# A change to a kernel

A Trainium2 kernel in raw Bass. Each change is traced through the code before it is run; then its result is given, and at the end why.

## The inputs

From the reference program:

~~~python
kernel_name = 'mk_adaln_d1_jaxref_r2_370ba4'
~~~

The reference program's inputs, by name, type and shape:

~~~text
L0_attn_x: float32 [8, 2048, 512]
L0_attn_time_decay: float32 [512]
L0_attn_time_first: float32 [512]
L0_attn_Wk: float32 [512, 512]
L0_attn_Wv: float32 [512, 512]
L0_attn_Wr: float32 [512, 512]
L0_attn_Wo: float32 [512, 512]
L0_attn_ln_gamma: float32 [512]
L0_attn_ln_beta: float32 [512]
L0_ffn_router_w0: float32 [512, 32]
L0_ffn_wg0: float32 [32, 512, 256]
L0_ffn_wu0: float32 [32, 512, 256]
L0_ffn_wd0: float32 [32, 256, 512]
L0_ffn_router_w1: float32 [512, 32]
L0_ffn_wg1: float32 [32, 512, 256]
L0_ffn_wu1: float32 [32, 512, 256]
L0_ffn_wd1: float32 [32, 256, 512]
L0_c: float32 [8, 512]
L0_wmod: float32 [512, 3072]
~~~

## The kernel

This version passes the check below. Parts that the changes do not touch are left out, as marked.

~~~python
from contextlib import ExitStack
import concourse.bass as bass
import concourse.mybir as mybir
P = 128
F32 = mybir.dt.float32
F32R = mybir.dt.float32r
BF16 = mybir.dt.bfloat16
U32 = mybir.dt.uint32
ALU = mybir.AluOpType
ACT = mybir.ActivationFunctionType
AX_X = mybir.AxisListType.X
EPS = 1e-5
TT = 512
TJ = TT // P
BANK = 512
NBANK = 8
CA1, SA, CB1, SB, GA, GBH = range(6)
PROJ = ((0, 1, 2), (8, 9, 10), (11, 12, 13), (18, 20, 21))
OUTP, RANK, BACKT, LOGIT, FRONTT = 3, 7, 14, 19, 22
GROUPS = 26
def wait(eng, sem, value):
    if isinstance(value, int) and value <= 0:
        return
    eng.wait_ge(sem, value)
def gate(eng, *waits):
    waits = [(sem, value if isinstance(value, int) else eng.to_reg(value)) for sem, value in waits]
    if not isinstance(waits[0][1], int):
        eng.wait_ge(waits[0][0], 1)
    for sem, value in waits:
        wait(eng, sem, value)
def cnt(b, s, per, k):
    if isinstance(b, int):
        return (4 * b + s) * per + k
    return b * (4 * per) + (s * per + k)
def dcnt(b, s, k=1):
    q = 16 * k
# ... lines 37 to 64 stand in the diff
    KC = C // P
    STEPS = N // TT
    SPB = T // TT
    G, E = 2, rw.shape[1] // 2
    GE = G * E
    H = 256
    WROW = KC * 2 * H + (H // P) * C
    ROWS = GE * N // P
    TILES = 2 * N // P + E
# ... lines 74 to 80 stand in the diff
    list_d = nc.dram_tensor("list_d", ((ROWS + 1) * P, 2), F32, kind="Internal").ap()
    wsp_d = nc.dram_tensor("wsp_d", (GE * P, 2 * WROW), F32, kind="Internal").ap()
    with ExitStack() as whole:
        ident = whole.enter_context(nc.sbuf_tensor("ident", [P, P], F32))
        ps = whole.enter_context(nc.psum_tensor("ps", [P, NBANK, BANK], F32))
# ... lines 86 to 90 left out
def stage_a(nc, L):
    B, KC, GE, E, G, C = L["B"], L["KC"], L["GE"], L["E"], L["G"], L["C"]
    N, wex, out = L["N"], L["wex"], L["out"]
    ps, ident, base, first_entry = L["ps"], L["ident"], L["base"], L["first_entry"]
    xf, mod_d, h2g_d, list_d, wsp_d = L["xf"], L["mod_d"], L["h2g_d"], L["list_d"], L["wsp_d"]
    ROWS = L["ROWS"]
    R = TJ * G
    with ExitStack() as ctx:
        def sb(name, shape, dt=F32):
            return ctx.enter_context(nc.sbuf_tensor(name, shape, dt))
        def sem(name):
            return nc.alloc_semaphore(name)
        xin = sb("xin", [P, 4, TJ, C])
        hb = sb("hb", [P, TJ, C])
# ... lines 105 to 107 left out
        wTh = sb("wTh", [P, 3, KC, C], F32R)
        wTl = sb("wTl", [P, 3, KC, C], F32R)
        woh = sb("woh", [P, KC, C], F32R)
        wol = sb("wol", [P, KC, C], F32R)
# ... lines 112 to 117 left out
        kv = sb("kv", [P, TT])
        wk = sb("wk", [P, TT])
        aa = sb("aa", [P, 2, TT])
# ... lines 121 to 128 stand in the diff
        lgt = sb("lgt", [P, R, E])
        m8 = sb("m8", [P, R, 8])
        i8 = sb("i8", [P, R, 8], U32)
# ... lines 132 to 140 left out
        mod = sb("mod", [P, 5, C])
# ... lines 142 to 150 left out
        half = sb("half", [P, TJ])
        stf, mvf, vaf, rsf = sb("stf", [P, TJ, 6]), sb("mvf", [P, TJ, 2]), sb("vaf", [P, TJ]), sb("rsf", [P, TJ])
        nmg = sb("nmg", [P, TJ])
        stg, mvg, vag, rsg = sb("stg", [P, TJ, 6]), sb("mvg", [P, TJ, 2]), sb("vag", [P, TJ]), sb("rsg", [P, TJ])
        stb, mvb, vab, rsb = sb("stb", [P, TJ, 6]), sb("mvb", [P, TJ, 2]), sb("vab", [P, TJ]), sb("rsb", [P, TJ])
        setup(nc, L, locals())
        x_in = [sem(f"x_in{i}") for i in range(4)]
# ... lines 158 to 164 stand in the diff
        logit_done = sem("logit_done")
        frontT_done = sem("frontT_done")
        out_done = sem("out_done")
# ... lines 168 to 174 left out
        stg_hi = sem("stg_hi")
# ... lines 176 to 180 left out
        h_half, h_ready = sem("h_half"), sem("h_ready")
# ... lines 182 to 194 left out
        wo_scaled, stg_lo = sem("wo_scaled"), sem("stg_lo")
        def bank(s, q):
            return ps[:, (s * GROUPS + q) % NBANK, :]
# ... lines 198 to 202 left out
        def bank_free(pe, b, s, q):
            at = s * GROUPS + q - NBANK
            while isinstance(b, int) and at > -GROUPS and not worked(4 * b + at // GROUPS, at % GROUPS):
                at -= NBANK
            s0, q0 = at // GROUPS, at % GROUPS
# ... lines 208 to 223 left out
        def _(sp):
            def load_x(b, s):
                row = (b * (4 * TT) + s * TT) if s < 4 else ((b + 1) % B) * (4 * TT) + (s - 4) * TT
                gate(sp, (x1_out, cnt(b, s - 4, 16, 16)), (h2_half, cnt(b, s - 4, 4, 4)))
                sp.dma_start(xin[:, s % 4], xf[bass.ds(row, TT), :].rearrange("(j p) c -> p j c", p=P)
                             ).then_inc(x_in[s % 4], 16)
            def store_x1(b, s):
                wait(sp, x1_ready, cnt(b, s, 4, 4))
                row = b * (4 * TT) + s * TT
                sp.dma_start(out[bass.ds(row, TT), :].rearrange("(j p) c -> p j c", p=P), xin[:, s % 4]
                             ).then_inc(x1_out, 16)
            def store_h2(b, s):
                wait(sp, h2_ready, cnt(b, s, 4, 4))
                row = b * (4 * TT) + s * TT
                sp.dma_start(h2g_d[bass.ds(row, TT), 0:C].rearrange("(j p) c -> p j c", p=P), h2[:]
                             ).then_inc(h2_out, 16)
            def spread_gate(b):
                sp.dma_start(h2g_d[bass.ds(b * (4 * TT), 4 * TT), C:2 * C],
                             mod_d[bass.ds(b, 1), GBH * C:(GBH + 1) * C].to_broadcast([4 * TT, C])
                             ).then_inc(gb_out, 16)
            def load_mod(b, first, n, sem_):
                sp.dma_start(mod[:, first:first + n, :].rearrange("p r c -> p (r c)"),
# ... lines 246 to 299 stand in the diff
            load_mod(0, CA1, 2, modf_in)
            load_x(0, 1)
            load_mod(0, CB1, 2, modb_in)
            load_mod(0, GA, 1, ga_in)
            stage_in(0, 0)
            stage_in(0, 1)
            rows = list_d[0:ROWS * P, :].rearrange("(p a n) c -> p a (n c)", p=P, n=8 * P)
            pattern = h2T[:].rearrange("p k t -> p (k t)")
            sp.dma_start(rows, pattern.unsqueeze(1).to_broadcast([P, ROWS // (8 * P), 8 * P * 2])).then_inc(listed, 16)
# ... lines 309 to 311 left out
            for at in (N, N + P):
                for half in range(2):
                    sp.dma_start(h2g_d[at:at + P, half * C:(half + 1) * C], zero).then_inc(zeroed, 16)
                sp.dma_start(out[at:at + P, :], zero).then_inc(zeroed, 16)
# ... lines 316 to 320 left out
            store_x1(B, -1)
            store_h2(B, -1)
            stage_out(B - 1, JOBS - 1)
# ... lines 324 to 337 stand in the diff
                nc.tensor.matmul(o, lh, rh, start=first, stop=False)
                nc.tensor.matmul(o, lh, rl, start=False, stop=False)
                return nc.tensor.matmul(o, ll, rh, start=False, stop=last)
# ... lines 341 to 373 left out
                        last = nc.tensor.transpose(bank(s, FRONTT + k)[:, j * P:(j + 1) * P],
                                                   hb[:, j, k * P:(k + 1) * P], ident[:])
                    last.then_inc(frontT_done, 1)
# ... lines 377 to 383 stand in the diff
                    for k in range(KC):
                        last = split3(bank(s, OUTP + j), sTh[:, k, t], sTl[:, k, t],
                                      woh[:, k, :], wol[:, k, :], k == 0, k == KC - 1)
# ... lines 387 to 426 left out
        def _(act):
# ... lines 428 to 436 left out
                                     bias=bias[:, 2, dc:dc + 1]).then_inc(r_sig, 1)
            def hi(b, s, dc):
                act.wait_ge(s_ready, cnt(b, s, 4, dc + 1))
# ... lines 440 to 455 stand in the diff
                wait(act, w_ready, cnt(b, s - 1, 2, 2))
                nc.scalar.activation(e2[:], d2[:], ACT.Exp).then_inc(exped, 1)
                for r in range(R):
                    nc.scalar.activation(lgt[:, r, :], lgt[:, r, :], ACT.Exp, bias=nm[:, r:r + 1],
                                         accum_out=den[:, r:r + 1]).then_inc(exped, 1)
            def turned(b, s):
                for k in range(KC):
# ... lines 463 to 466 left out
                    nc.scalar.copy(h2T[:, k, :], bank(s, BACKT + k)).then_inc(h2T_copied, 1)
            def logits(b, s):
# ... lines 469 to 471 left out
                nc.scalar.copy(lgt[:].rearrange("p r e -> p (r e)"), bank(s, LOGIT)[:, 0:R * E]).then_inc(lg_copied, 1)
# ... lines 473 to 477 left out
            def front(b, s):
                for k in range(KC):
                    act.wait_ge(frontT_done, cnt(b, s + 1, 4, k + 1))
                    wait(act, proj_done, cnt(b, s, 12, 12))
# ... lines 482 to 513 stand in the diff
                step(0, s, True)
            with act.Fori(1, B) as b:
                for s in range(4):
                    step(b, s, False)
# ... lines 518 to 522 left out
        def _(pool):
            def rstd(var_sem, var, per_done, rs, done, b, s):
                pool.wait_ge(var_sem, cnt(b, s, 1, 1))
                wait(pool, per_done, cnt(b, s - 1, 4, 4))
                nc.gpsimd.tensor_tensor(rs[:], var[:], half[:], ALU.pow).then_inc(done, 1)
            def receive(b, s, dc):
                pool.wait_ge(wkv_ready, cnt(b, s, 4, dc + 1))
                pool.wait_ge(r_sig, cnt(b, s, 4, dc + 1))
# ... lines 531 to 550 stand in the diff
                nc.gpsimd.tensor_tensor(sTl[:, dc, :], sg[:, dc % 2, :], sTh[:, dc, :].bitcast(F32),
                                        ALU.subtract).then_inc(s_split, 1)
            def scatter(b, s, first, last):
                if first == 0:
                    if isinstance(b, int) and b == 0 and s == 0:
                        pool.wait_ge(listed, 32)
                    gate(pool, (slot_ready, cnt(b, s, 1, 1)), (w_ready, cnt(b, s, 2, 2)), (id_ready, cnt(b, s, 1, 1)))
                for i in range(first, last):
                    nc.gpsimd.indirect_dma_start(
                        out=list_d, out_offset=bass.IndirectOffsetOnAxis(ap=sidx[:, s % 2, i:i + 1], axis=0),
# ... lines 561 to 598 stand in the diff
                step(0, s, True)
            with pool.Fori(1, B) as b:
                for s in range(4):
                    step(b, s, False)
            rstd(b_var, vab, h2_ready, rsb, b_rstd, B, -1)
            scatter(B, -2, 0, 16)
            scatter(B, -1, 0, 16)
# ... lines 606 to 608 left out
        def _(dve):
            V = nc.vector
            def norm_front(b, s, part):
                u = s % 4
                if part == 0:
# ... lines 614 to 617 left out
                    for j in range(TJ):
                        gate(dve, (f_stats, cnt(b, s, 4, j + 1)),
# ... lines 620 to 624 left out
                elif part == 1:
                    if s % 4 == 0:
                        row = b + s // 4
                        dve.wait_ge(modf_in, 16 * (row + 1) if isinstance(b, int) else b * 16 + (s // 4 + 1) * 16)
                    wait(dve, frontT_done, cnt(b, s - 1, 4, 4))
                    for j in range(TJ):
                        V.scalar_tensor_tensor(out=hb[:, j, :], in0=xin[:, u, j, :], scalar=mvf[:, j, 0:1],
                                               in1=mod[:, CA1, :], op0=ALU.subtract, op1=ALU.mult).then_inc(h_half, 1)
                elif part == 2:
                    dve.wait_ge(f_rstd, cnt(b, s, 1, 1))
                    for j in range(TJ):
                        dve.wait_ge(h_half, cnt(b, s, 4, j + 1))
                        V.scalar_tensor_tensor(out=hb[:, j, :], in0=hb[:, j, :], scalar=rsf[:, j:j + 1],
                                               in1=mod[:, SA, :], op0=ALU.mult, op1=ALU.add).then_inc(h_ready, 1)
                    for j in range(TJ):
                        dve.wait_ge(h_ready, cnt(b, s, 4, j + 1))
                        wait(dve, g_aggr, cnt(b, s - 1, 4, 4))
                        V.bn_stats(stg[:, j, :], hb[:, j, :]).then_inc(g_stats, 1)
                    for j in range(TJ):
                        gate(dve, (g_stats, cnt(b, s, 4, j + 1)),
                             (g_var, cnt(b, s - 1, 1, 1)), (g_nm, cnt(b, s - 1, 1, 1)))
                        V.bn_aggr(mvg[:, j, :], stg[:, j, :]).then_inc(g_aggr, 1)
# ... lines 647 to 649 left out
                else:
                    dve.wait_ge(g_rstd, cnt(b, s, 1, 1))
                    wait(dve, z_ready, cnt(b, s - 1, 4, 4))
                    V.scalar_tensor_tensor(out=nmg[:], in0=mvg[:, :, 0], scalar=-1.0, in1=rsg[:],
                                           op0=ALU.mult, op1=ALU.mult).then_inc(g_nm, 1)
            def split_x(b, s):
                for k in range(KC):
                    dve.wait_ge(x_hi, cnt(b, s + 1, 4, k + 1))
                    V.tensor_tensor(xTl[:, k, :], bank(s, FRONTT + k), xTh[:, k, :].bitcast(F32),
                                    ALU.subtract).then_inc(x_split, 1)
            def chunk(b, s, dc):
# ... lines 661 to 664 left out
                V.scalar_tensor_tensor(out=kv[:], in0=bank(s, PROJ[dc][1]), scalar=bias[:, 1, dc:dc + 1],
                                       in1=kb[:], op0=ALU.add, op1=ALU.mult).then_inc(kv_ready, 1)
# ... lines 667 to 674 left out
                V.scalar_tensor_tensor(out=wk[:], in0=kv[:], scalar=gs[:, dc, s:s + 1],
                                       in1=pw[:, dc, :], op0=ALU.mult, op1=ALU.mult).then_inc(wk_ready, 1)
                dve.wait_ge(wk_ready, cnt(b, s, 4, dc + 1))
                dve.wait_ge(carry, cnt(b, s, 4, dc + 1))
                V.tensor_tensor_scan(cs[:, 1:TT + 1], ones[:, 0:1].to_broadcast([P, TT]), wk[:],
                                     cs[:, 0:1], ALU.mult, ALU.add).then_inc(scan, 1)
# ... lines 681 to 683 left out
                V.scalar_tensor_tensor(out=aa[:, u, :], in0=kv[:], scalar=tfc[:, dc:dc + 1],
                                       in1=cs[:, 0:TT], op0=ALU.mult, op1=ALU.add).then_inc(wkv_ready, 1)
            def residual(b, s):
# ... lines 687 to 694 left out
                for j in range(TJ):
                    gate(dve, (b_stats, cnt(b, s, 4, j + 1)),
# ... lines 697 to 701 left out
            def modulate(b, s):
# ... lines 703 to 706 left out
                for j in range(TJ):
                    V.scalar_tensor_tensor(out=h2[:, j, :], in0=xin[:, s % 4, j, :], scalar=mvb[:, j, 0:1],
                                           in1=mod[:, CB1, :], op0=ALU.subtract, op1=ALU.mult).then_inc(h2_half, 1)
                dve.wait_ge(b_rstd, cnt(b, s, 1, 1))
                for j in range(TJ):
                    dve.wait_ge(h2_half, cnt(b, s, 4, j + 1))
                    V.scalar_tensor_tensor(out=h2[:, j, :], in0=h2[:, j, :], scalar=rsb[:, j:j + 1],
                                           in1=mod[:, SB, :], op0=ALU.mult, op1=ALU.add).then_inc(h2_ready, 1)
            def topk(b, s):
                for r in range(R):
                    if r == 0:
                        gate(dve, (lg_copied, cnt(b, s, 1, 1)),
                             (top_idx, cnt(b, s - 1, 8, 8)), (top_kept, cnt(b, s - 1, 2, 2)))
                    V.max(m8[:, r, :], lgt[:, r, :]).then_inc(top_max, 1)
                for r in range(R):
                    gate(dve, (top_max, cnt(b, s, 8, r + 1)), (idx_f, cnt(b, s - 1, 1, 1)))
                    V.max_index(i8[:, r, :], m8[:, r, :], lgt[:, r, :]).then_inc(top_idx, 1)
                wait(dve, exped, cnt(b, s - 1, 9, 9))
                V.tensor_scalar(nm[:], m8[:, :, 0], -1.0, None, ALU.mult).then_inc(top_kept, 1)
                V.tensor_tensor(d2[:], m8[:, :, 1], m8[:, :, 0], ALU.subtract).then_inc(top_kept, 1)
# ... lines 727 to 733 left out
                V.tensor_tensor(hit[:], iota[:].unsqueeze(1).unsqueeze(1).to_broadcast([P, 2, R, E]),
                                ixf[:].rearrange("p r k -> p k r").unsqueeze(3).to_broadcast([P, 2, R, E]),
# ... lines 736 to 740 left out
            def place(b, s):
# ... lines 742 to 746 left out
                V.tensor_tensor(qq[:], o[:, 0:TJ * GE].rearrange("p (j e) -> p j e", j=TJ),
                                base[:].unsqueeze(1).to_broadcast([P, TJ, GE]), ALU.add).then_inc(rank_read, 1)
# ... lines 749 to 751 left out
                V.tensor_tensor(hit[:].rearrange("p k r e -> p k (r e)"), hit[:].rearrange("p k r e -> p k (r e)"),
                                qq[:].rearrange("p j e -> p (j e)").unsqueeze(1).to_broadcast([P, 2, R * E]),
                                ALU.mult).then_inc(at_hit, 1)
# ... lines 755 to 762 left out
                V.tensor_tensor(wv[:, :, 1], e2[:], wv[:, :, 0], ALU.mult).then_inc(w_ready, 1)
# ... lines 764 to 784 left out
            for part in range(4):
                norm_front(0, 0, part)
# ... lines 787 to 799 left out
def setup(nc, L, A):
    B, KC, C, E, GE = L["B"], L["KC"], L["C"], L["E"], L["GE"]
# ... lines 802 to 805 left out
     oneb, bias, tdc, tfc, gmc, btc, half, hit, h2T, pairs, mod, aa, sg) = (A[n] for n in names)
# ... lines 807 to 814 left out
    with ExitStack() as ctx:
        def sem(name):
            return nc.alloc_semaphore(name)
# ... lines 818 to 827 left out
        def _(sp):
            for i, t in enumerate((tdc, tfc, gmc, btc)):
                sp.dma_start(t[:], L["vec"][i]).then_inc(small_in, 16)
            sp.dma_start(aa[:, 0, 0:KC * B], L["cT"]).then_inc(small_in, 16)
            for w in range(3):
                sp.dma_start(raw[w], L["wkvr"][w].rearrange("(k p) d -> p k d", p=P)).then_inc(raw_in[w], 16)
# ... lines 834 to 838 left out
            sp.dma_start(rws[:], L["rw"].rearrange("(k p) e -> p k e", p=P)).then_inc(rw_in, 16)
            for i, r in enumerate(ORDER):
                sp.wait_ge(row_done, i + 1)
                sp.dma_start(L["mod_d"][:, r * C:(r + 1) * C], mrow[i]).then_inc(mod_out, 16)
# ... lines 843 to 870 left out
        def _(act):
# ... lines 872 to 875 left out
            for w in range(3):
                act.wait_ge(scaled, KC * (w + 1))
                nc.scalar.copy(wTh[:, w], raw[w]).then_inc(hi, 1)
        @block.tensor
        def _(pe):
            for w in range(3):
# ... lines 882 to 884 left out
                for dc in range(KC):
                    for k in range(KC):
                        at = w * KC + dc
                        last = nc.tensor.matmul(ps[:, 6, at:at + 1], raw[w][:, k, dc * P:(dc + 1) * P],
# ... lines 889 to 898 left out
        def _(dve):
# ... lines 900 to 906 left out
            V.tensor_tensor(csil, cin, csig, ALU.mult).then_inc(silu, 1)
            for w in range(3):
                dve.wait_ge(raw_in[w], 16)
                dve.wait_ge(biased, w + 1)
                for k in range(KC):
                    V.tensor_scalar(raw[w][:, k, :], raw[w][:, k, :], gmc[:, k:k + 1], None,
                                    ALU.mult).then_inc(scaled, 1)
            V.tensor_copy(bias[:].rearrange("p w k -> p (w k)"), ps[:, 6, 0:3 * KC])
            for w in range(3):
                dve.wait_ge(hi, w + 1)
                V.tensor_tensor(wTl[:, w], raw[w], wTh[:, w].bitcast(F32), ALU.subtract)
# ... lines 918 to 921 left out
            while m < TT:
                V.tensor_tensor(pw[:, :, m:2 * m], pw[:, :, 0:m], tdn.unsqueeze(2).to_broadcast([P, KC, m]),
                                ALU.mult).then_inc(chain, 1)
                n[0] += 1
                dve.wait_ge(chain, n[0])
                link(V.tensor_tensor(tdn, tdn, tdn, ALU.mult))
                m *= 2
            for i in range(3):
                link(V.tensor_tensor(gs[:, :, i + 1:i + 2], gs[:, :, i:i + 1], tdn.unsqueeze(2), ALU.mult))
            for i, r in enumerate(ORDER):
# ... lines 932 to 937 left out
                else:
                    sign, size = kv[0:B, :], wk[0:B, :]
                    link(V.tensor_scalar(size, p, -1.0, None, ALU.mult))
                    link(V.tensor_tensor(size, size, p, ALU.max))
                    link(V.tensor_scalar(size, size, 0.25, 0.5 if r == GBH else 1.0, ALU.max, ALU.mult))
                    link(V.tensor_scalar(sign, p, 0.0, 2.0, ALU.is_ge, ALU.mult))
                    V.scalar_tensor_tensor(out=mrow[i], in0=sign, scalar=-1.0, in1=size, op0=ALU.add,
                                           op1=ALU.mult).then_inc(row_done, 1)
                    dve.wait_ge(row_done, i + 1)
def stage_c(nc, L):
    KC, C, H, N, E, GE, G, B = L["KC"], L["C"], L["H"], L["N"], L["E"], L["GE"], L["G"], L["B"]
    ROWS, TILES, SLOTS, COLS = L["ROWS"], L["TILES"], L["SLOTS"], L["COLS"]
    ps, ident, base, first_entry = L["ps"], L["ident"], L["base"], L["first_entry"]
    h2g_d, list_d, wsp_d, wex, out = L["h2g_d"], L["list_d"], L["wsp_d"], L["wex"][1], L["out"]
# ... lines 952 to 954 left out
    RING = 8
    NIT = SLOTS // 8
    PER = TILES // W
    with ExitStack() as ctx:
        def sb(name, shape, dt=F32):
            return ctx.enter_context(nc.sbuf_tensor(f"c_{name}", shape, dt))
        def sem(name):
            return ctx.enter_context(nc.semaphore(f"c_{name}"))
# ... lines 963 to 979 left out
        over = sb("over", [P, COLS])
        row = sb("row", [P, COLS])
# ... lines 982 to 988 left out
        before = sb("before", [1, COLS * P])
        odd = sb("odd", [P, COLS * P])
        must = sb("must", [1, COLS * P], U32)
        wt = sb("wt", [P, W, 2 * KC * 2 * H + 2 * HC * C], F32R)
        xg = sb("xg", [P, RING, 2 * C])
# ... lines 994 to 999 left out
        yo = sb("yo", [P, 4, C])
        wc = sb("wc", [P, 4])
        stg = sb("stg", [P, 3, 1024])
        sgh = sb("sgh", [P, 3, 1024], F32R)
        numbered, chain, listed, l_in = sem("numbered"), sem("chain"), sem("listed"), sem("l_in")
        t_done, t_idx, t_ws, t_exp = sem("t_done"), sem("t_idx"), sem("t_ws"), sem("t_exp")
        w_gu, w_d = ([sem(f"{n}{u}") for u in range(W)] for n in ("w_gu", "w_d"))
        x_in = [sem(f"x_in{r}") for r in range(RING)]
        xT_done, gu_done, hT_done, y_done = sem("xT_done"), sem("gu_done"), sem("hT_done"), sem("y_done")
        x_hi, x_lo, silu, h_ready, h_hi, h_lo = (sem(n) for n in ("x_hi", "x_lo", "silu", "h_ready", "h_hi", "h_lo"))
        wc_ready, y_ready, added = sem("wc_ready"), sem("y_ready"), [sem("added0"), sem("added1")]
        t_max, t_must = sem("t_max"), sem("t_must")
        stg_hi, stg_lo = sem("stg_hi"), sem("stg_lo")
        stg_in, stg_out = ([sem(f"{n}{k}") for k in range(3)] for n in ("stg_in", "stg_out"))
# ... lines 1014 to 1017 left out
        def job(it, k, per=1):
# ... lines 1019 to 1021 left out
        def _(sp):
            def expert(n):
                return sp.value_load(eord[0:1, bass.ds(n, 1)], min_val=0, max_val=GE - 1)
            def weights(it, s):
# ... lines 1026 to 1028 left out
                loads = ((w_gu[u], gu_done, 0, GU), (w_d[u], y_done, GU, GU + 2 * HC * C))
                if isinstance(n, int) and n < W:
                    for sem_, _, a, z in loads:
                        sp.dma_start(wt[:, u, a:z].bitcast(F32), wsp_d[bass.ds(e * P, P), a:z]).then_inc(sem_, 16)
                    return
                for sem_, used, a, z in loads:
                    gate(sp, (used, cp(it, s - W)))
                    old = expert(n - W)
                    with sp.If_ne(sp.to_reg(e), sp.to_reg(old)):
                        sp.dma_start(wt[:, u, a:z].bitcast(F32), wsp_d[bass.ds(e * P, P), a:z]).then_inc(sem_, 16)
                    with sp.Else():
                        sp.sem_inc(sem_, 16)
            def turn(it):
                for s in range(8):
                    weights(it, s)
            sp.wait_ge(t_exp, 1)
            turn(0)
            with sp.Fori(1, E) as it:
                turn(it)
            for k in range(3):
                sp.wait_ge(stg_out[k], E * 32)
            with sp.Fori(E, NIT) as it:
                turn(it)
            for u in range(W):
                sp.wait_ge(w_gu[u], 16 * (SLOTS // W))
                sp.wait_ge(w_d[u], 16 * (SLOTS // W))
        @block.gpsimd
        def _(pool):
            def gather(n):
                nc.gpsimd.indirect_dma_start(
                    out=xg[:, n % RING, :], out_offset=None, in_=h2g_d,
                    in_offset=bass.IndirectOffsetOnAxis(ap=idx[:, n:n + 1], axis=0)).then_inc(x_in[n % RING], 16)
# ... lines 1061 to 1070 left out
                    in_offset=bass.IndirectOffsetOnAxis(ap=rowu[:, c:c + 1], axis=0)).then_inc(l_in, 16)
            pool.wait_ge(t_idx, 1)
            for n in range(RING):
# ... lines 1074 to 1079 stand in the diff
                    pool.wait_ge(added[(n - 1) % 2], need)
                elif n > 0:
                    pool.wait_ge(added[(n - 1) % 2], 16)
                if n > 1:
                    pool.wait_ge(added[n % 2], 16 * (n // 2))
# ... lines 1085 to 1092 stand in the diff
        def _(pe):
            def split3(o, lh, ll, rh, rl, first, last):
                nc.tensor.matmul(o, lh, rh, start=first, stop=False)
                nc.tensor.matmul(o, lh, rl, start=False, stop=False)
                return nc.tensor.matmul(o, ll, rh, start=False, stop=last)
            def turn_x(it, s):
                r = s % RING
                pe.wait_ge(x_in[r], rnd(it, s, RING))
# ... lines 1101 to 1105 left out
            def gate_up(it, s):
# ... lines 1107 to 1109 left out
                wait(pe, h_ready, cp(it, s - 2))
# ... lines 1111 to 1114 left out
            def turn_h(it, s):
                v = s % 2
                pe.wait_ge(h_ready, cp(it, s))
# ... lines 1118 to 1121 left out
            def down(it, s):
# ... lines 1123 to 1125 left out
                wait(pe, y_ready, cp(it, s - 2))
                for q in range(HC):
                    hi, lo = (wt[:, u, a + q * C:a + (q + 1) * C] for a in (GU, GU + HC * C))
                    last = split3(ps[:, 6 + v, :], hTh[:, v, q, :], hTl[:, v, q, :], hi, lo, q == 0, q == HC - 1)
                last.then_inc(y_done, 1)
            def turn(it, first=False, final=False):
                for s in range(8):
                    gate_up(it, s)
                    if not (first and s == 0):
                        down(it, s - 1) if s else down(it - 1, 7)
                    if not (final and s >= 6):
                        turn_x(it, s + 2)
                    turn_h(it, s)
# ... lines 1139 to 1157 left out
            turn(0, first=True)
            with pe.Fori(1, NIT - 1) as it:
                turn(it)
            turn(NIT - 1, final=True)
            down(NIT - 1, 7)
        @block.scalar
        def _(act):
            def swish(it, s):
                act.wait_ge(gu_done, cp(it, s))
                wait(act, h_ready, cp(it, s - 2))
                nc.scalar.activation(sil[:, s % 2, :], ps[:, s % 2, 0:H], ACT.Silu).then_inc(silu, 1)
            def xhi(it, s):
                act.wait_ge(xT_done, cp(it, s))
                wait(act, gu_done, cp(it, s - 2))
                nc.scalar.copy(xh[:, s % 2].rearrange("p k t -> p (k t)"), ps[:, 4 + s % 2, :]).then_inc(x_hi, 1)
            def hhi(it, s):
                act.wait_ge(hT_done, cp(it, s))
                wait(act, y_done, cp(it, s - 2))
                nc.scalar.copy(hTh[:, s % 2].rearrange("p q t -> p (q t)"), ps[:, 2 + s % 2, 0:H]).then_inc(h_hi, 1)
            def weight(it, s):
                wait(act, y_ready, cp(it, s - 4))
                nc.scalar.copy(wc[:, s % 4:s % 4 + 1], ws[:, bass.ds(it * 8 + s, 1)]).then_inc(wc_ready, 1)
            def split_in(it, k):
                rows = bass.ds(it * P, P)
                wait(act, stg_out[k], it * 32)
                act.dma_start(stg[:, k], wex[rows, k * 1024:(k + 1) * 1024]).then_inc(stg_in[k], 16)
            def split_hi(it, k):
                act.wait_ge(stg_in[k], it * 16 + 16)
                nc.scalar.copy(sgh[:, k], stg[:, k]).then_inc(stg_hi, 1)
# ... lines 1187 to 1193 stand in the diff
                    swish(it, s)
                    if not (final and s >= 6):
                        xhi(it, s + 2)
                    hhi(it, s)
                    weight(it, s)
                    if splitting:
                        if s in (0, 3, 6):
                            split_hi(it, s // 3)
                        if s in (1, 4, 7):
                            split_out(it, s // 3)
                        if s == 2 and not first:
                            split_in(it, 2)
                        if s in (4, 7) and not (isinstance(it, int) and it == E - 1):
                            split_in(it + 1, s // 3 - 1)
# ... lines 1208 to 1212 left out
            turn(0, splitting=True, first=True)
            with act.Fori(1, E - 1) as it:
                turn(it, splitting=True)
            turn(E - 1, splitting=True)
            with act.Fori(E, NIT - 1) as it:
                turn(it)
            turn(NIT - 1, final=True)
        @block.vector
        def _(dve):
# ... lines 1222 to 1227 left out
            def find_lists():
                V.memset(ones[:], 1.0)
                link(V.tensor_tensor(tiles[:], base[:], first_entry[:], ALU.subtract))
# ... lines 1231 to 1237 left out
                for g in range(G):
                    last = V.tensor_tensor_scan(cum[:, g * E:(g + 1) * E], ones[:, 0:1].to_broadcast([P, E]),
                                                tiles[:, g * E:(g + 1) * E], start[:, g:g + 1], ALU.mult, ALU.add)
                dve.wait_ge(numbered, 1)
                link(V.tensor_scalar(sgrp[:], slot[:], 1.0 * TILES, None, ALU.is_ge))
                link(V.tensor_scalar(sg288[:], sgrp[:], 1.0 * TILES, None, ALU.mult))
                V.tensor_scalar(lim[:], sgrp[:], 1.0 * E, E - 1.0, ALU.mult, ALU.add)
                link(V.tensor_tensor(loc[:], slot[:], sg288[:], ALU.subtract))
# ... lines 1246 to 1249 left out
                link(V.scalar_tensor_tensor(out=place[:], in0=lane[:], scalar=1.0 * PER, in1=deep[:],
                                            op0=ALU.mult, op1=ALU.add))
                cumb = cum[:].unsqueeze(1).to_broadcast([P, COLS, GE])
                link(V.tensor_tensor(past[:], cumb, place[:].unsqueeze(2).to_broadcast([P, COLS, GE]), ALU.is_le))
                V.tensor_reduce(eidx[:], past[:], AX_X, ALU.add)
                link(V.tensor_tensor(ended[:], past[:], cumb, ALU.mult))
# ... lines 1256 to 1258 left out
                link(V.tensor_tensor(began[:], place[:], began[:], ALU.subtract))
                link(V.scalar_tensor_tensor(out=row[:], in0=eidx[:], scalar=1.0 * (N // P), in1=began[:],
                                            op0=ALU.mult, op1=ALU.add))
                link(V.scalar_tensor_tensor(out=row[:], in0=over[:], scalar=2.0 * ROWS, in1=row[:],
                                            op0=ALU.mult, op1=ALU.add))
                link(V.tensor_scalar(row[:], row[:], 1.0 * ROWS, None, ALU.min))
                V.tensor_tensor(eidx[:], eidx[:], lim[:], ALU.min)
                V.tensor_copy(rowu[:], row[:]).then_inc(listed, 1)
            def keep_lists():
# ... lines 1268 to 1270 left out
                link(V.scalar_tensor_tensor(out=cand[:], in0=lists[:, :, :, 0], scalar=1.0 * N, in1=lists[:, :, :, 0],
                                            op0=ALU.is_lt, op1=ALU.mult))
# ... lines 1273 to 1275 left out
                link(V.scalar_tensor_tensor(out=odd[:], in0=flat(0), scalar=1.0 * N, in1=odd[:],
                                            op0=ALU.is_ge, op1=ALU.mult))
# ... lines 1278 to 1292 left out
                link(V.tensor_tensor(meet[:, 0, 0:n1], meet[:, 0, 0:n1], meet[:, 1, 0:n1], ALU.mult))
                dve.wait_ge(numbered, 2)
                V.scalar_tensor_tensor(out=must[:, 0:n1], in0=meet[:, 0, 0:n1], scalar=16.0, in1=before[:, 0:n1],
                                       op0=ALU.mult, op1=ALU.add).then_inc(t_must, 1)
            def hidden(it, s):
# ... lines 1298 to 1300 left out
                V.tensor_tensor(hh[:, v, :], ps[:, v, H:2 * H], sil[:, v, :], ALU.mult).then_inc(h_ready, 1)
            def xlo(it, s):
                dve.wait_ge(x_hi, cp(it, s))
                V.tensor_tensor(xl[:, s % 2].rearrange("p k t -> p (k t)"), ps[:, 4 + s % 2, :],
                                xh[:, s % 2].rearrange("p k t -> p (k t)").bitcast(F32), ALU.subtract).then_inc(x_lo, 1)
            def hlo(it, s):
                dve.wait_ge(h_hi, cp(it, s))
                V.tensor_tensor(hTl[:, s % 2].rearrange("p q t -> p (q t)"), ps[:, 2 + s % 2, 0:H],
                                hTh[:, s % 2].rearrange("p q t -> p (q t)").bitcast(F32), ALU.subtract).then_inc(h_lo, 1)
            def weigh(it, s):
# ... lines 1311 to 1313 left out
                V.scalar_tensor_tensor(out=yo[:, s % 4, :], in0=ps[:, 6 + s % 2, :], scalar=wc[:, s % 4:s % 4 + 1],
                                       in1=xg[:, s % RING, C:2 * C], op0=ALU.mult, op1=ALU.mult).then_inc(y_ready, 1)
            def stage_lo(it, k):
                dve.wait_ge(stg_hi, job(it, k))
                V.tensor_tensor(stg[:, k].bitcast(F32R), stg[:, k], sgh[:, k].bitcast(F32), ALU.subtract).then_inc(stg_lo, 1)
            def turn(it, first=False, splitting=False, final=False):
                for s in range(8):
                    hidden(it, s)
                    if not (first and s == 0):
                        weigh(it, s - 1) if s else weigh(it - 1, 7)
                    if not (final and s >= 6):
                        xlo(it, s + 2)
                    hlo(it, s)
                    if splitting and s in (0, 3, 6):
                        stage_lo(it, s // 3)
# ... lines 1329 to 1332 left out
            turn(0, first=True, splitting=True)
            with dve.Fori(1, E) as it:
                turn(it, splitting=True)
            with dve.Fori(E, NIT - 1) as it:
                turn(it)
            turn(NIT - 1, final=True)
            weigh(NIT - 1, 7)
def kernel(**inputs):
# ... lines 1341 to 1345 left out
    E, C, H = a["L0_ffn_wg0"].shape
    KC, HC = C // P, H // P
    def experts(i):
        wg, wu = (a[f"L0_ffn_{n}{i}"].reshape(E, KC, P, H) for n in ("wg", "wu"))
        gu = np.stack([wg, wu], axis=3).transpose(0, 2, 1, 3, 4).reshape(E * P, KC * 2 * H)
        wd = a[f"L0_ffn_wd{i}"].reshape(E, HC, P, C).transpose(0, 2, 1, 3).reshape(E * P, HC * C)
        return np.concatenate([gu, wd], axis=1)
    arrays = {
# ... lines 1354 to 1357 left out
        "wo": a["L0_attn_Wo"].T,
# ... lines 1359 to 1368 left out
    out = nc.dram_tensor("out", (x.shape[0] * x.shape[1] + 2 * P, C), mybir.dt.from_np(x.dtype), kind="ExternalOutput").ap()
    build(nc, t["x"], t["vec"], t["wkvr"], t["wo"], t["rw"],
# ... lines 1371 to 1373 left out
~~~

## The check

Each version is built for the chip and then run in the instruction-level simulator with its race detector on. The run must end, and the outputs must be finite and agree with the reference within bounds. A version can fail by a data race, a semaphore race, a deadlock, NaN or inf, wrong values, a read of memory that it has not written, or a refusal by the build. The simulator fills memory that was never written with NaN and refuses most reads of bytes that still belong to an earlier tile.

## Change 1, to the kernel above

~~~diff
--- before.py
+++ after.py
@@ -37,28 +37,27 @@
     if isinstance(b, int):
         return (2 * b + s // 2 + 1) * q
     return b * (2 * q) + (s // 2 + 1) * q
-def jobs_of(s):
-    first = (0, 4, 7, 10, 14)
-    return range(first[s], first[s + 1])
-JOBS = 14
-SPLITS = 12
-HALF_OF = {1: 0, 2: 1}
+JOBS = 28
+PER_STEP = 7
+WO_PART = {2: 0, 3: 1, 4: 2, 5: 3}
+SPLITS = JOBS - len(WO_PART)
 def split_no(j):
-    return j if j == 0 else j - len(HALF_OF)
+    return j if j < 2 else j - len(WO_PART)
 def jn(b, j, per, k):
     if isinstance(b, int):
         return (b * JOBS + j) * per + k
     return b * (JOBS * per) + (j * per + k)
 def jin(b, j):
     if isinstance(b, int):
-        return (b * (JOBS // 2) + j // 2 + 1) * 16
-    return b * (JOBS // 2 * 16) + (j // 2 + 1) * 16
+        return (b * (JOBS // 4) + j // 4 + 1) * 16
+    return b * (JOBS // 4 * 16) + (j // 4 + 1) * 16
 def jout(b, j):
-    done = j if j <= 0 else max(j - 2, 1)
+    row, at = (0, j) if j >= 0 else (-1, j + JOBS)
+    n = row * (SPLITS // 2) + sum(i not in WO_PART for i in range(at % 2, at + 1, 2))
     if isinstance(b, int):
-        return (b * SPLITS + done) * 32
-    return b * (SPLITS * 32) + done * 32
-PARTS = ((0, 2048), (1024, 3072), (4096, 5120))
+        return (b * (SPLITS // 2) + n) * 32
+    return b * (SPLITS // 2 * 32) + n * 32
+PARTS = ((0, 2048), (512, 2560), (1024, 3072), (1536, 3584), (4096, 5120), (4608, 5632))
 def build(nc, x, vec, wkvr, wo, rw, wex, cT, wmod, out):
     B, T, C = x.shape
     N = B * T
@@ -74,7 +73,7 @@
     SLOTS = G * TILES
     COLS = -(-SLOTS // P)
     assert SPB == 4 and KC == 4 and C == BANK and TILES % 8 == 0 and N % P == 0 and E == B * 4
-    assert GROUPS * SPB % NBANK == 0 and SPLITS == 3 * 4 and WROW == 3 * 1024
+    assert GROUPS * SPB % NBANK == 0 and SPLITS == 6 * 4 and WROW == 6 * 512
     xf = x.rearrange("b t c -> (b t) c")
     mod_d = nc.dram_tensor("mod_d", (B, 6 * C), F32, kind="Internal").ap()
     h2g_d = nc.dram_tensor("h2g_d", (N + 2 * P, 2 * C), F32, kind="Internal").ap()
@@ -121,8 +120,8 @@
         sTh = sb("sTh", [P, KC, TT], F32R)
         sTl = sb("sTl", [P, KC, TT], F32R)
         h2 = sb("h2", [P, TJ, C])
-        sraw = sb("sraw", [P, 2, 1024])
-        shigh = sb("shigh", [P, 1024], F32R)
+        sraw = sb("sraw", [P, 4, C])
+        shigh = sb("shigh", [P, 2, C], F32R)
         sidx = sb("sidx", [P, 2, R * 2], U32)
         pairs = sb("pairs", [P, 2, R * 2, 2])
         rws = sb("rws", [P, KC, GE])
@@ -158,7 +157,8 @@
         x1_out, h2_out, gb_out = sem("x1_out"), sem("h2_out"), sem("gb_out")
         modf_in, modb_in, ga_in = sem("modf_in"), sem("modb_in"), sem("ga_in")
         listed, zeroed = sem("listed"), sem("zeroed")
-        stg_in, stg_out = [sem("stg_in0"), sem("stg_in1")], sem("stg_out")
+        stg_in = [sem(f"stg_in{i}") for i in range(4)]
+        stg_out = [sem("stg_out0"), sem("stg_out1")]
         scattered = [sem("scattered0"), sem("scattered1")]
         proj_done = sem("proj_done")
         backT_done = sem("backT_done")
@@ -246,54 +246,50 @@
                              mod_d[bass.ds(b, 1), first * C:(first + n) * C].to_broadcast([P, n * C])
                              ).then_inc(sem_, 16)
             def split_at(b, j):
-                e, part = split_no(j) // 3, split_no(j) % 3
+                e, part = split_no(j) // 6, split_no(j) % 6
                 return bass.ds(b * (4 * P) + e * P, P), part
             def stage_out(b, j):
                 wait(sp, stg_lo, jn(b, j, 1, 1))
-                if j not in HALF_OF:
+                if j not in WO_PART:
                     rows, part = split_at(b, j)
-                    for col, tile in zip(PARTS[part], (shigh[:].bitcast(F32), sraw[:, j % 2])):
-                        sp.dma_start(wsp_d[rows, col:col + 1024], tile).then_inc(stg_out, 16)
+                    for col, tile in zip(PARTS[part], (shigh[:, j % 2].bitcast(F32), sraw[:, j % 4])):
+                        sp.dma_start(wsp_d[rows, col:col + C], tile).then_inc(stg_out[j % 2], 16)
             def stage_in(b, j):
                 at = b
                 if j >= JOBS:
                     b, j, at = b + 1, j - JOBS, (b + 1) % B
-                gate(sp, (stg_lo, jn(b, j - 2, 1, 1)), (stg_out, jout(b, j - 1)))
-                u = j % 2
-                if j in HALF_OF:
-                    half = HALF_OF[j]
-                    src = L["wo"][half * 2 * P:(half + 1) * 2 * P, :].rearrange("(k p) d -> p k d", p=P)
-                    sp.dma_start(sraw[:, u].rearrange("p (k d) -> p k d", k=2), src).then_inc(stg_in[u], 16)
+                gate(sp, (stg_lo, jn(b, j - 4, 1, 1)), (stg_out[j % 2], jout(b, j - 4)))
+                if j in WO_PART:
+                    k = WO_PART[j]
+                    sp.dma_start(sraw[:, j % 4], L["wo"][k * P:(k + 1) * P, :]).then_inc(stg_in[j % 4], 16)
                 else:
                     rows, part = split_at(at, j)
-                    sp.dma_start(sraw[:, u], wex[0][rows, part * 1024:(part + 1) * 1024]).then_inc(stg_in[u], 16)
+                    sp.dma_start(sraw[:, j % 4], wex[0][rows, part * C:(part + 1) * C]).then_inc(stg_in[j % 4], 16)
             def step(b, s, first):
-                jobs = list(jobs_of(s))
-                def stored(j):
+                def turn(i):
+                    j = s * PER_STEP + i
                     if not (first and j == 0):
                         stage_out(b - 1 if j == 0 else b, (j - 1) % JOBS)
-                def loaded(j):
-                    if not (first and j == 0):
-                        stage_in(b, j + 1)
-                stored(jobs[0])
+                    stage_in(b, j + 2)
+                turn(0)
                 load_x(b, s + 2)
-                loaded(jobs[0])
+                turn(1)
+                turn(2)
                 if s == 2:
-                    gate(sp, (wo_scaled, 2 * b + 2), (h_ready, cnt(b, 3, 4, 4)))
+                    gate(sp, (wo_scaled, 4 * b + 4), (h_ready, cnt(b, 3, 4, 4)))
                     load_mod((b + 1) % B, CA1, 2, modf_in)
                     load_mod((b + 1) % B, GA, 1, ga_in)
-                stored(jobs[1])
                 if not (first and s == 0):
                     store_x1(b, s - 1)
-                loaded(jobs[1])
+                turn(3)
                 if not (first and s == 0):
                     store_h2(b, s - 1)
                 if s == 0 and not first:
                     wait(sp, h2_ready, cnt(b, -1, 4, 4))
                     load_mod(b, CB1, 2, modb_in)
-                for j in jobs[2:]:
-                    stored(j)
-                    loaded(j)
+                turn(4)
+                turn(5)
+                turn(6)
                 if s == 3:
                     spread_gate(b)
             load_x(0, 0)
@@ -324,14 +320,15 @@
             sp.wait_ge(x1_out, 16 * 4 * B)
             sp.wait_ge(h2_out, 16 * 4 * B)
             sp.wait_ge(gb_out, 16 * B)
-            sp.wait_ge(stg_out, 32 * SPLITS * B)
+            for par in range(2):
+                sp.wait_ge(stg_out[par], 32 * SPLITS // 2 * B)
             for par in range(2):
                 sp.wait_ge(x_in[par], 16 * (B + 1))
                 sp.wait_ge(x_in[2 + par], 16 * B)
             sp.wait_ge(modf_in, 16 * (B + 1))
             sp.wait_ge(ga_in, 16 * (B + 1))
-            sp.wait_ge(stg_in[0], 16 * (JOBS // 2 * B + 1))
-            sp.wait_ge(stg_in[1], 16 * (JOBS // 2 * B))
+            for i in range(4):
+                sp.wait_ge(stg_in[i], 16 * (JOBS // 4 * B + (i < 2)))
         @block.tensor
         def _(pe):
             def split3(o, lh, ll, rh, rl, first, last):
@@ -377,7 +374,7 @@
             def output(b, s):
                 pe.wait_ge(s_split, cnt(b, s - 1, 4, 4))
                 if s == 1:
-                    pe.wait_ge(stg_lo, jn(b, 2, 1, 1))
+                    pe.wait_ge(stg_lo, jn(b, 5, 1, 1))
                 for j in range(TJ):
                     t = slice(j * P, (j + 1) * P)
                     bank_free(pe, b, s, OUTP + j)
@@ -440,16 +437,15 @@
                 wait(act, out_done, cnt(b, s - 1, 4, 4))
                 nc.scalar.copy(sTh[:, dc, :], sg[:, dc % 2, :]).then_inc(s_hi, 1)
             def stage_hi(b, j):
-                act.wait_ge(stg_in[j % 2], jin(b, j))
-                if j in HALF_OF:
-                    half = HALF_OF[j]
-                    act.wait_ge(wo_scaled, 2 * b + (half + 1))
+                act.wait_ge(stg_in[j % 4], jin(b, j))
+                if j in WO_PART:
+                    act.wait_ge(wo_scaled, 4 * b + (WO_PART[j] + 1))
                     wait(act, out_done, cnt(b, -1, 4, 4))
-                    dst = woh[:, 2 * half:2 * half + 2, :].rearrange("p k d -> p (k d)")
+                    dst = woh[:, WO_PART[j], :]
                 else:
-                    wait(act, stg_out, jout(b, j))
-                    dst = shigh[:]
-                nc.scalar.copy(dst, sraw[:, j % 2]).then_inc(stg_hi, 1)
+                    wait(act, stg_out[j % 2], jout(b, j - 2))
+                    dst = shigh[:, j % 2]
+                nc.scalar.copy(dst, sraw[:, j % 4]).then_inc(stg_hi, 1)
             def soften(b, s):
                 act.wait_ge(top_kept, cnt(b, s, 2, 2))
                 act.wait_ge(top_idx, cnt(b, s, 8, 8))
@@ -482,32 +478,34 @@
                     nc.scalar.copy(xTh[:, k, :], bank(s, FRONTT + k)).then_inc(x_hi, 1)
             def step(b, s, first):
                 back_too = not (first and s == 0)
-                jobs = list(jobs_of(s))
+                at = s * PER_STEP
                 chunk_k(b, s, 0)
                 chunk_r(b, s, 0)
                 if not (first and s < 2):
                     soften(b, s - 2)
+                stage_hi(b, at)
                 hi(b, s, 0)
+                stage_hi(b, at + 1)
                 normed(b, s)
                 chunk_k(b, s, 1)
-                stage_hi(b, jobs[0])
+                stage_hi(b, at + 2)
                 chunk_r(b, s, 1)
                 chunk_k(b, s, 2)
                 if back_too:
                     turned(b, s)
                 hi(b, s, 1)
-                stage_hi(b, jobs[1])
+                stage_hi(b, at + 3)
                 chunk_r(b, s, 2)
                 chunk_k(b, s, 3)
+                stage_hi(b, at + 4)
                 if back_too:
                     logits(b, s)
                 hi(b, s, 2)
-                stage_hi(b, jobs[2])
                 front(b, s)
+                stage_hi(b, at + 5)
                 chunk_r(b, s, 3)
                 hi(b, s, 3)
-                for j in jobs[3:]:
-                    stage_hi(b, j)
+                stage_hi(b, at + 6)
             normed(0, -1)
             front(0, -1)
             for s in range(4):
@@ -531,20 +529,19 @@
                 nc.gpsimd.tensor_tensor(sg[:, dc % 2, :], sg[:, dc % 2, :], aa[:, dc % 2, :], ALU.mult
                                         ).then_inc(s_ready, 1)
             def scale_wo(b, j):
-                if HALF_OF[j] == 0:
+                if WO_PART[j] == 0:
                     pool.wait_ge(ga_in, (b + 1) * 16 if isinstance(b, int) else b * 16 + 16)
-                pool.wait_ge(stg_in[j % 2], jin(b, j))
-                half = sraw[:, j % 2].rearrange("p (k d) -> p k d", k=2)
-                nc.gpsimd.tensor_tensor(half, half, mod[:, GA:GA + 1, :].to_broadcast([P, 2, C]),
-                                        ALU.mult).then_inc(wo_scaled, 1)
+                pool.wait_ge(stg_in[j % 4], jin(b, j))
+                nc.gpsimd.tensor_tensor(sraw[:, j % 4], sraw[:, j % 4], mod[:, GA, :], ALU.mult).then_inc(wo_scaled, 1)
             def stage_lo(b, j):
                 pool.wait_ge(stg_hi, jn(b, j, 1, 1))
-                if j in HALF_OF:
-                    half = HALF_OF[j]
-                    dst, high = (t[:, 2 * half:2 * half + 2, :].rearrange("p k d -> p (k d)") for t in (wol, woh))
+                if j in WO_PART:
+                    dst, high = wol[:, WO_PART[j], :], woh[:, WO_PART[j], :]
                 else:
-                    dst, high = sraw[:, j % 2].bitcast(F32R), shigh[:]
-                nc.gpsimd.tensor_tensor(dst, sraw[:, j % 2], high.bitcast(F32), ALU.subtract).then_inc(stg_lo, 1)
+                    dst, high = sraw[:, j % 4].bitcast(F32R), shigh[:, j % 2]
+                nc.gpsimd.tensor_tensor(dst, sraw[:, j % 4], high.bitcast(F32), ALU.subtract).then_inc(stg_lo, 1)
+                if j + 1 in WO_PART:
+                    scale_wo(b, j + 1)
             def lo(b, s, dc):
                 pool.wait_ge(s_hi, cnt(b, s, 4, dc + 1))
                 wait(pool, out_done, cnt(b, s - 1, 4, 4))
@@ -561,38 +558,36 @@
                         in_=pairs[:, s % 2, i, :], in_offset=None).then_inc(scattered[s % 2], 16)
             def step(b, s, first):
                 old = not (first and s < 2)
-                jobs = list(jobs_of(s))
+                at = s * PER_STEP
                 rstd(f_var, vaf, h_ready, rsf, f_rstd, b, s + 1)
                 receive(b, s, 0)
+                stage_lo(b, at)
                 lo(b, s, 0)
                 rstd(g_var, vag, z_ready, rsg, g_rstd, b, s + 1)
+                stage_lo(b, at + 1)
                 if not (first and s == 0):
                     rstd(b_var, vab, h2_ready, rsb, b_rstd, b, s - 1)
-                stage_lo(b, jobs[0])
                 if old:
-                    scatter(b, s - 2, 0, 5)
+                    scatter(b, s - 2, 0, 4)
+                stage_lo(b, at + 2)
                 receive(b, s, 1)
-                if s == 0:
-                    scale_wo(b, 1)
                 if old:
-                    scatter(b, s - 2, 5, 7)
+                    scatter(b, s - 2, 4, 6)
                 lo(b, s, 1)
+                stage_lo(b, at + 3)
                 if old:
-                    scatter(b, s - 2, 7, 10)
-                stage_lo(b, jobs[1])
+                    scatter(b, s - 2, 6, 9)
                 receive(b, s, 2)
                 if old:
-                    scatter(b, s - 2, 10, 12)
+                    scatter(b, s - 2, 9, 11)
+                stage_lo(b, at + 4)
                 lo(b, s, 2)
-                if s == 0:
-                    scale_wo(b, 2)
                 if old:
-                    scatter(b, s - 2, 12, 16)
-                stage_lo(b, jobs[2])
+                    scatter(b, s - 2, 11, 16)
+                stage_lo(b, at + 5)
                 receive(b, s, 3)
                 lo(b, s, 3)
-                for j in jobs[3:]:
-                    stage_lo(b, j)
+                stage_lo(b, at + 6)
             rstd(f_var, vaf, h_ready, rsf, f_rstd, 0, 0)
             rstd(g_var, vag, z_ready, rsg, g_rstd, 0, 0)
             for s in range(4):
@@ -1074,6 +1069,9 @@
                 gather(n)
             pool.wait_ge(t_must, 1)
             for n in range(SLOTS):
+                pool.wait_ge(y_ready, n + 1)
+                if n + RING < SLOTS:
+                    gather(n + RING)
                 need = pool.value_load(must[0:1, n - 1:n], min_val=16, max_val=8 * SLOTS) if n > 2 else 0
                 pool.wait_ge(y_ready, n + 1)
                 if n > 2:
@@ -1085,8 +1083,6 @@
                 nc.gpsimd.indirect_dma_start(
                     out=out, out_offset=bass.IndirectOffsetOnAxis(ap=idx[:, n:n + 1], axis=0),
                     in_=yo[:, n % 4, :], in_offset=None, compute_op=ALU.add).then_inc(added[n % 2], 16)
-                if n + RING < SLOTS:
-                    gather(n + RING)
             for par in range(2):
                 pool.wait_ge(added[par], 8 * SLOTS)
         @block.tensor
@@ -1187,7 +1183,7 @@
             def split_out(it, k):
                 rows = bass.ds(it * P + E * P, P)
                 act.wait_ge(stg_lo, job(it, k))
-                for col, tile in zip(PARTS[k], (sgh[:, k].bitcast(F32), stg[:, k])):
+                for col, tile in zip(((0, 2048), (1024, 3072), (4096, 5120))[k], (sgh[:, k].bitcast(F32), stg[:, k])):
                     act.dma_start(wsp_d[rows, col:col + 1024], tile).then_inc(stg_out[k], 16)
             def turn(it, splitting=False, first=False, final=False):
                 for s in range(8):
~~~

### Trace

1. Hunks in order.
 - Constants: `JOBS` 14 to 28, `PER_STEP = 7`, `WO_PART = {2: 0, 3: 1, 4: 2, 5: 3}`, `SPLITS` 24, `jin`, `jout`, six `PARTS`.
 - Assert: `WROW == 6 * 512`.
 - Buffers: `sraw` [P, 4, C], `shigh` [P, 2, C].
 - Semaphores: `stg_in` 2 to 4, `stg_out` 1 to 2.
 - SP: `split_at`, `stage_out`, `stage_in`, `step` with `turn(i)`, final waits.
 - PE: `output` waits `jn(b, 5, 1, 1)`.
 - ScalarE: `stage_hi` and its places in `step`.
 - GpSimd: `scale_wo` called from `stage_lo`; new order and new scatter cuts.
 - Stage c GpSimd: `gather(n + RING)` moves ahead of the scatter-add, with an extra `y_ready` wait.
 - Stage c ScalarE: the old three parts written out in `split_out`.

2. Sizes and constants. `sraw` is 4·512 = 2·1024 floats and `shigh` 2·512 = 1024 floats, so space does not grow. WROW = 4·2·256 + 2·512 = 3072 = 6·512. SPLITS = 28 − 4 = 24 = 6·4, four experts per b. Three more semaphores are small beside the 256 on the core, of which some are reserved; the full total cannot be formed.

3. Is the DRAM layout kept? Old part 0 put high at 0..1024 and low at 2048..3072. New parts 0 and 1 give 0/2048 and 512/2560, 512 wide. Parts 2 and 3 cover 1024/3072 and 1536/3584; parts 4 and 5 cover 4096/5120 and 4608/5632. Input columns `part * C` match. `split_no(6)` = 2 and `split_no(27)` = 23, so e runs 0 to 3. Stage c keeps its 1024-wide pieces through the literal. The layout is the same.

4. `jout` by hand. Even non-wo jobs are 0, 6, 8, ..., 26: twelve; odd also twelve. `jout(0, 0)` = 32; `jout(0, 4)` = 32, since 2 and 4 store nothing; `jout(0, 6)` = 64. `jout(b, -2)`: at = 26, n = −12 + 12 = 0, giving b·384. `jout(b, -4)`: at = 24, n = −1, giving b·384 − 32. For b = 0 these are nonpositive and `wait` skips them. The final wait, `32 * SPLITS // 2 * B`, is 384B.

5. Can different DMA increments meet a `stg_out` wait early? The Trainium skill's DMA page warns that DMAs sharing a semaphore can fill each other's count. `stage_in(j)` waits `stg_out[j%2]` for job j−4. At turn j−2, SP has issued stores only through j−3, and of parity j%2 the latest is j−4. ScalarE's `stage_hi(j)` waits for j−2; store j cannot exist before `stg_hi` of j. In both places the value is the full count of everything issued. Store j itself cannot begin until `stage_hi(j)` has seen j−2 landed, so only one job's two DMAs are outstanding per parity. Closed.

6. `stg_in` counts. Slot i gets seven loads per b; `jin(b, j)` = (7b + j//4 + 1)·16. Load j+4 waits `stg_lo` of job j, which follows both waiters of load j (`scale_wo`, `stage_hi`), so increments cannot mix. The last turn issues jobs 28 and 29, slots 0 and 1, matching `JOBS // 4 * B + (i < 2)`.

7. Reuse of buffers. `sraw[j%4]`: a new load waits for `stg_lo` j−4 (hence ScalarE's and GpSimd's reads) and for the store. For j = 8 the predecessor 4 is a wo job with no store; `stg_lo` covers its read. `shigh[j%2]`: for j = 6, `jout(b, 4)` demands the store of job 0, the true last user. A store implies `stg_lo`, so GpSimd's read is over too. Ordered.

8. The wo path. Load k fetches rows kP..kP+P into `sraw[:, j % 4]`. `stage_lo(b, 1)` calls `scale_wo(b, 2)`, which waits `ga_in` and `stg_in[2]`; `stage_hi(b, 2)` waits `wo_scaled` 4b+1. Later `stage_lo(2)`, (3), (4) scale 3, 4, 5. GpSimd's write and later read of the slice are ordered through ScalarE: `wo_scaled`, then `stg_hi`. Do `woh` and `wol` change under an earlier matmul? `wait(act, out_done, cnt(b, -1, 4, 4))` is 16b, all outputs of the former b; `wol` follows by `stg_hi`. PE at s = 1 needs `stg_lo` 28b+6, covering jobs 0 through 5. The operands are SBUF slices, legal for ScalarE and GpSimd.

9. Could step 0 deadlock on `out_done`? `stage_hi(b, 2)` now comes before `chunk_r(b, 0, 1)`. But `hi(b, 0, 0)` already waits the same 16b earlier in the queue, so no new edge arises.

10. ScalarE against GpSimd, s = 0. ScalarE: hi-job 0, hi 0, job 1, normed, job 2, chunk_r 1, turned, hi 1, job 3, chunk_r 2, job 4, logits, hi 2, front, job 5, chunk_r 3, hi 3, job 6. GpSimd: receive 0, lo-job 0, lo 0, rstd g, lo-job 1 with scale 2, rstd b, scatter, lo-job 2 with scale 3, receive 1, lo 1, lo-job 3 with scale 4, receive 2, lo-job 4 with scale 5, lo 2, lo-job 5, receive 3, lo 3, lo-job 6. Job 3 needs scale 3, before receive 1; job 4 needs scale 4, after lo 1; job 5 needs scale 5, after lo-job 4. Each wait points backwards. `receive(3)` after lo-job 5 needs chunk_r 3, behind job 5: no cycle.

11. ScalarE against SP. `stage_hi(at+2)` needs store at, issued in turn(1) after `load_x`, whose gates concern s−2. `stage_hi(at+4)` needs store at+2 in turn(3), behind `store_x1(b, s-1)` and, at s = 2, behind `h_ready` of step 3 and `wo_scaled` 4b+4. Is either produced after job at+4? `normed(b, s)`, already passed, works on step s+1 (the prologue runs `normed(0, -1)`), so needs `h_ready`. `turned(b, s)`, also passed, copies transposes of h2 of s−1 (skipped only at the first step), and h2 follows x1. `wo_scaled` is complete in step 0. The bodies of `normed`, `turned` and the DVE and PE orders are partly left out, so this rests on names and guards. `stage_hi(at+5)` needs store at+3 in turn(4), behind `store_h2(b, s-1)`, likewise produced before `turned`. At s = 0 the CB1 reload there waits the same `h2_ready`. `stage_hi(at+6)` needs load at+6 (turn 4) and store at+4 (turn 5). No cycle shows.

12. First and last trips. The prologue loads 0 and 1, turn(0) loads 2. The last `stage_out(B - 1, JOBS - 1)` remains after the loops and stores job 27. Scatter cuts 0–4–6–9–11–16 cover all sixteen, with the gate at first == 0.

13. Stage c gather. `pool.wait_ge(y_ready, n + 1)` precedes `gather(n + RING)` into `xg[:, n % RING]`. Is slot n still being read? `weigh` of n reads `xg[:, s % RING, C:2 * C]` and increments `y_ready`; PE's transpose of n feeds the matmuls whose result `weigh` reads. The scatter-add reads `yo` and `idx`, not `xg`, so passing it is harmless. The source `h2g_d` is not written here, and `x_in[r]` for n was consumed before `y_ready` n+1. The `must` and `added` waits are unchanged. The second `y_ready` wait is redundant.

14. Weighing: counts, slot reuse and queue orders all close. The riskiest new access is ScalarE's write of `shigh[:, j % 2]` while an earlier store may read it, closed by `wait(act, stg_out[j % 2], jout(b, j - 2))`. Remaining doubt is a cycle through left-out DVE or PE ordering. The forecast is a pass.

Verdict before the run: it passes the check (chance of passing: 87 in 100).

### Result

The version passed the check. It also gave the right result on a Trainium2 chip.

## Why change 1 passed

A near version failed with a data race:

~~~text
RaceCondition: Single-core race (core 0)
WRITE(wsp_d) without proper synchronization with prior op WRITE(wsp_d) that updates c_stg_out0 to 16, but this WRITE only waited on c_stg_out0 >= 0 since its last clear or decrement (128 increments before that are not counted). Both are SDMA packets (numbered per (queue, engine) ring, over the whole run, in the order their producers registered them): prior is packets on HWDGE queue of Activation (qActDynamicHW) engines 0,1,2,3,4,5,6,7,8,9,10,11,12,13,14,15 (#3 on engine 0); current is packets on HWDGE queue of Activation (qActDynamicHW) engines 0,1,2,3,4,5,6,7,8,9,10,11,12,13,14,15 (#5 on engi [cut]
[cut]
~~~

From that version to this one:

~~~diff
--- before.py
+++ after.py
@@ -1184,5 +1184,5 @@
                 rows = bass.ds(it * P + E * P, P)
                 act.wait_ge(stg_lo, job(it, k))
-                for col, tile in zip(PARTS[k], (sgh[:, k].bitcast(F32), stg[:, k])):
+                for col, tile in zip(((0, 2048), (1024, 3072), (4096, 5120))[k], (sgh[:, k].bitcast(F32), stg[:, k])):
                     act.dma_start(wsp_d[rows, col:col + 1024], tile).then_inc(stg_out[k], 16)
             def turn(it, splitting=False, first=False, final=False):
~~~

The change makes `PARTS` six pieces of 512 columns, but stage c's `split_out` still writes 1024 columns: `wsp_d[rows, col:col + 1024]`. The place most easily broken is its piece table. The literal `((0, 2048), (1024, 3072), (4096, 5120))[k]` keeps it right. The writes cover 0–1024 and 2048–3072 (k = 0), 1024–2048 and 3072–4096 (k = 1), 4096–5120 and 5120–6144 (k = 2). They are disjoint and fill 2·3072 columns.

The near version reads `PARTS[k]`. Then k = 1 starts at 512 and 2560, so its high piece 512–1536 overlaps columns 512–1024 of k = 0's high piece. The low pieces overlap in 2560–3072.

The message reports two writes of `wsp_d` on the Activation queue, the prior one raising `c_stg_out0` to 16. The pair is likely the high pieces of k = 0 and k = 1, since the second piece raises `stg_out[1]` and no wait for `stg_out[0]` stands between.

The rule comes from the message and the Trainium skill's DMA page: sharing an issuing queue does not order two DMA writes to the same bytes; a completion wait must. Disjoint columns need none. The near version was not run on a chip.

In stage a, `jout` gates the new per-parity stores, and the race-checked run passed with it.

The trace in hindsight. Step 3 decided it: the literal keeps stage c's 1024-wide pieces. It did not work out the overlap that `PARTS[k]` would have caused.

Step 11 is false in general: "`stage_hi(at+2)` needs store at". At s = 0, jobs 2 to 5 are in `WO_PART`; their `stage_hi` waits for `stg_in`, `wo_scaled` and `out_done` and directly for no store. "store at+4 (turn 5)" also fails there: job 4 is never stored, and `jout(b, 4)` asks for job 0's store. Step 6 is also wrong in "The last turn issues jobs 28 and 29": each turn makes one `stage_in(b, j + 2)`, so at s = 3 `turn(5)` issues job 28 and `turn(6)` issues job 29; its counts still hold. The other steps recount correctly.

Step 11 also rested on the left-out body of `normed` and the left-out DVE and PE orders. The pass settles that no cycle stopped this run; the chip run gave the right result too.

To carry over. When a shared table of column offsets is cut finer, check every user that still writes the old width. Overlapping DRAM writes issued on one queue need a completion wait between them.
